# A change to a kernel

A Trainium2 kernel in Tile for eight cores. Each change is traced through the code before it is run; then its result is given, and at the end why.

## The inputs

From the reference program:

~~~python
kernel_name = 'mk_decoder_preln_d1_seqx_r4_8a57bb'
~~~

The reference program's inputs, by name, type and shape, before any split over the cores:

~~~text
x: bfloat16 [8, 100, 512]
ctx_2048: bfloat16 [8, 361, 512]
L0_attn_w_qkv: bfloat16 [1536, 512]
L0_attn_b_qkv: bfloat16 [1536]
L0_attn_w_out: bfloat16 [512, 512]
L0_attn_b_out: bfloat16 [512]
L0_xattn_Wq: bfloat16 [512, 512]
L0_xattn_bq: bfloat16 [512]
L0_xattn_Wk: bfloat16 [512, 512]
L0_xattn_bk: bfloat16 [512]
L0_xattn_Wv: bfloat16 [512, 512]
L0_xattn_bv: bfloat16 [512]
L0_xattn_Wo: bfloat16 [512, 512]
L0_xattn_bo: bfloat16 [512]
L0_ffn_gate_w: bfloat16 [8, 512]
L0_ffn_gate_b: bfloat16 [8]
L0_ffn_W1: bfloat16 [8, 256, 512]
L0_ffn_W2: bfloat16 [8, 512, 256]
L0_ffn_W3: bfloat16 [8, 256, 512]
L0_ffn_Ws1: bfloat16 [256, 512]
L0_ffn_Ws2: bfloat16 [512, 256]
L0_ffn_Ws3: bfloat16 [256, 512]
~~~

## The kernel

This version passes the check below.

~~~python
import math
import concourse.bass as bass
import concourse.tile as tile
from concourse import mybir
from concourse.kernels.custom_comms.mesh import tile_mesh_allgather_device
BF = mybir.dt.bfloat16
F32 = mybir.dt.float32
ALU = mybir.AluOpType
ACT = mybir.ActivationFunctionType
AX = mybir.AxisListType
ET = mybir.EngineType
T = 100
C = 361
CP = 363
D = 512
E = 8
NEG = -1.0e30
EPS = 1e-5
SC = 1.0 / math.sqrt(32.0)
KC = [(0, 121), (121, 120), (241, 120)]
BAT = ("core_a", "core_b", "hbm")
def input_shard_spec():
    return {"x": (BAT, None, None), "ctx_2048": (BAT, None, None)}
def kernel(tc, ins, outs):
    nc = tc.nc
    out = outs[0]
    ins = {k: (v[:] if len(v.shape) == 1 else v[:, :] if len(v.shape) == 2 else v[:, :, :]) for k, v in ins.items()}
    with (
        tc.sbuf_pool(name="w", bufs=1) as wp,
        tc.sbuf_pool(name="sb", bufs=1) as sb,
        tc.sbuf_pool(name="rot", bufs=2) as rot,
        tc.psum_pool(name="ps", bufs=1) as ps,
    ):
        ops = []
        def at(t, fn):
            ops.append((t, len(ops), fn))
        cnt = [0]
        def bk(shape, dt=F32):
            return pst("b", shape, dt, 6)
        def pst(tag, shape, dt=F32, bufs=1):
            cnt[0] += 1
            return ps.tile(shape, dt, name=f"{tag}{cnt[0]}", tag=tag, bufs=bufs)
        def mm(o, l, r, st, sp=False):
            nc.tensor.matmul(o, lhsT=l, rhs=r, start=st, stop=sp, skip_group_check=True)
        def rg(t, g):
            return t[32 * g : 32 * g + 32]
        def wtile(name, rows, cols):
            return wp.tile([128, cols // 128, rows], BF, name=name)
        P = {}
        with tc.manual_schedule(engines={ET.PE, ET.Activation, ET.DVE, ET.Pool, ET.SP}):
            x = sb.tile([T, D], BF, name="x")
            nc.sync.dma_start(out=x[:], in_=ins["x"][0])
            def wT(name, src, rows, cols, eng=nc.sync):
                t = wtile(name, rows, cols)
                eng.dma_start_transpose(out=t[:], in_=src)
                return t
            wk = wT("wk", ins["L0_attn_w_qkv"][512:1024, :], 512, 512)
            nc.scalar.preload_act_table_set("natural_log_exp_and_others")
            wq = wT("wq", ins["L0_attn_w_qkv"][0:512, :], 512, 512)
            ctx = sb.tile([121, 3, D], BF, name="ctx")
            wv = wT("wv", ins["L0_attn_w_qkv"][1024:1536, :], 512, 512)
            wo = wT("wo", ins["L0_attn_w_out"], 512, 512)
            xk = wT("xk", ins["L0_xattn_Wk"], 512, 512)
            xq = wT("xq", ins["L0_xattn_Wq"], 512, 512)
            xv = wT("xv", ins["L0_xattn_Wv"], 512, 512)
            xo = wT("xo", ins["L0_xattn_Wo"], 512, 512)
            ws1 = wT("ws1", ins["L0_ffn_Ws1"], 256, 512)
            ws3 = wT("ws3", ins["L0_ffn_Ws3"], 256, 512)
            ws2 = wT("ws2", ins["L0_ffn_Ws2"], 512, 256)
            w1, w3, w2 = [], [], []
            for e in range(0, E, 2):
                w1.append(wT(f"w1_{e}", ins["L0_ffn_W1"][e : e + 2].rearrange("e i d -> (e i) d"), 512, 512))
                w3.append(wT(f"w3_{e}", ins["L0_ffn_W3"][e : e + 2].rearrange("e i d -> (e i) d"), 512, 512))
                w2.append(wT(f"w2_{e}", ins["L0_ffn_W2"][e : e + 2].rearrange("e d i -> (e d) i"), 1024, 256))
            ident = sb.tile([128, 128], BF, name="ident")
            nc.gpsimd.memset(ident[:], 1.0)
            nc.gpsimd.affine_select(
                out=ident[:], in_=ident[:], compare_op=ALU.is_equal, fill=0.0, base=0,
                pattern=[[-1, 128]], channel_multiplier=1,
            )
            ones = sb.tile([128, 128], BF, name="ones")
            nc.vector.memset(ones[:], 1.0)
            zeros = sb.tile([128, D], BF, name="zeros")
            nc.vector.memset(zeros[:], 0.0)
            B1 = sb.tile([128, D], BF, name="B1")
            nc.vector.memset(B1[:], 0.0)
            B = sb.tile([128, D], BF, name="B")
            nc.vector.memset(B[:], 0.0)
            nc.gpsimd.dma_start(out=B1[0:3, :], in_=ins["L0_attn_b_qkv"].rearrange("(a n) -> a n", a=3))
            mkq = sb.tile([T, T], BF, name="mkq")
            nc.gpsimd.memset(mkq[:], 0.0)
            nc.gpsimd.affine_select(
                out=mkq[:], in_=mkq[:], compare_op=ALU.is_ge, fill=NEG, base=0,
                pattern=[[1, T]], channel_multiplier=-1,
            )
            ctxT = sb.tile([128, 4, CP], BF, name="ctxT")
            dw = sb.tile([T, 128], BF, name="dw")
            stdz = sb.tile([128, T], BF, name="stdz")
            mine = sb.tile([128, D], BF, name="mine")
            gw = sb.tile([8, D], BF, name="gw")
            gb = sb.tile([T, E], BF, name="gb")
            def ctxload(j):
                o, n = KC[j]
                nc.gpsimd.dma_start(out=ctx[0:n, j, :], in_=ins["ctx_2048"][0, o : o + n, :])
            def bload(row, nm):
                nc.gpsimd.dma_start(out=B[row : row + 1, :], in_=ins[nm].rearrange("(a n) -> a n", a=1))
            bload(3, "L0_attn_b_out")
            bload(5, "L0_xattn_bo")
            bload(32, "L0_xattn_bq")
            ctxload(0)
            nc.gpsimd.memset(ctxT[:], 0.0)
            ctxload(1)
            nc.gpsimd.memset(dw[:], 0.0)
            nc.gpsimd.memset(stdz[:], 0.0)
            nc.gpsimd.memset(mine[:], 0.0)
            ctxload(2)
            bvB = sb.tile([121, D], BF, name="bvB")
            nc.gpsimd.dma_start(out=bvB[:], in_=ins["L0_xattn_bv"].partition_broadcast(121))
            nc.gpsimd.dma_start(out=gw[:], in_=ins["L0_ffn_gate_w"])
            nc.gpsimd.dma_start(out=gb[:], in_=ins["L0_ffn_gate_b"].partition_broadcast(T))
            bm4 = sb.tile([128, 4], F32, name="bm4")
            nc.vector.tensor_reduce(
                out=bm4[:], in_=ident[:].rearrange("p (g c) -> p g c", g=4), axis=AX.X, op=ALU.add
            )
            bm = sb.tile([128, 4, T], BF, name="bm")
            nc.vector.tensor_copy(out=bm[:], in_=bm4[:].unsqueeze(2).to_broadcast([128, 4, T]))
            sel8 = sb.tile([128, 8, 128], BF, name="sel8")
            nc.vector.tensor_copy(out=sel8[:], in_=ident[:, 0:8].unsqueeze(2).to_broadcast([128, 8, 128]))
            st = sb.tile([T, 6], F32, name="st")
            mv = sb.tile([T, 2], F32, name="mv")
            l1 = sb.tile([T, 1], F32, name="l1")
            rs1 = sb.tile([T, 1], F32, name="rs1")
            xn = sb.tile([T, D], BF, name="xn")
            xT = sb.tile([128, 4, T], BF, name="xT")
            def f():
                nc.vector.bn_stats(out=st[:], in_=x[:])
                nc.vector.bn_aggr(out=mv[:], in_=st[:])
                nc.scalar.activation(l1[:], mv[:, 1:2], ACT.Ln, bias=EPS)
                nc.scalar.activation(rs1[:], l1[:], ACT.Exp, scale=-0.5)
                nc.vector.tensor_scalar(
                    out=xn[:], in0=x[:], scalar1=mv[:, 0:1], scalar2=rs1[:], op0=ALU.subtract, op1=ALU.mult
                )
                for hf in range(2):
                    pt = bk([128, 2, T], BF)
                    for k in range(2):
                        kk = 2 * hf + k
                        nc.tensor.transpose(pt[:, k, :], xn[:, 128 * kk : 128 * kk + 128], ident[0:T, 0:T])
                    if hf:
                        nc.scalar.copy(xT[:, 2:4], pt[:])
                    else:
                        nc.vector.tensor_copy(out=xT[:, 0:2], in_=pt[:])
            at(2.2, f)
            def warm(n, w=400):
                if "warm" not in P:
                    P["warm"] = pst("y", [128, D])
                for _ in range(n):
                    mm(P["warm"][:, 0:w], zeros[:, 0:128], zeros[:, 0:w], True, True)
            at(0.5, lambda: warm(7))
            at(5.75, lambda: warm(2))
            at(5.95, lambda: warm(1))
            at(6.15, lambda: warm(1))
            at(6.3, lambda: warm(1))
            qz = sb.tile([128, 4, 4, T], BF, name="qz")
            kT = sb.tile([128, 4, T], BF, name="kT")
            pT = sb.tile([T, 4, 4, T], BF, name="pT")
            v = sb.tile([T, D], BF, name="v")
            def kproj():
                pk = bk([128, 4, T])
                for c in range(4):
                    for k in range(4):
                        mm(pk[:, c, :], wk[:, k, 128 * c : 128 * c + 128], xT[:, k, :], k == 0, k == 3)
                nc.scalar.copy(kT[:], pk[:])
            def qproj(c):
                pq = bk([128, T])
                for k in range(4):
                    mm(pq[:], wq[:, k, 128 * c : 128 * c + 128], xT[:, k, :], k == 0)
                mm(pq[:], B1[:, 128 * c : 128 * c + 128], sel8[:, 0, 0:T], False, True)
                nc.vector.tensor_tensor(
                    out=qz[:, c], in0=pq[:].unsqueeze(1).to_broadcast([128, 4, T]), in1=bm[:], op=ALU.mult
                )
            def sview(c):
                return P["s", c][:]
            def smask(c):
                P["s", c] = bk([T, 4, T])
                mm(sview(c), ident[0:T, 0:T], mkq[:].unsqueeze(1).to_broadcast([T, 4, T]), True)
            def sself(c):
                mm(sview(c), kT[:, c, :], qz[:, c], False, True)
                nc.scalar.activation(pT[:, c], sview(c), ACT.Exp, scale=SC)
            def vproj(i):
                if i == 0:
                    P["v"] = bk([T, D])
                if i < 4:
                    mm(P["v"][:], xT[:, i, :], wv[:, i, :], i == 0)
                else:
                    mm(P["v"][:], sel8[:, 2, 0:T], B1[:], False, True)
                    nc.vector.tensor_copy(out=v[:], in_=P["v"][:])
            for c in range(4):
                at(2.0 + 0.01 * c, lambda c=c: smask(c))
            at(4.8, kproj)
            at(5.70, lambda: qproj(0))
            at(5.80, lambda: qproj(1))
            at(5.90, lambda: qproj(2))
            at(6.00, lambda: sself(0))
            at(6.10, lambda: qproj(3))
            at(6.20, lambda: sself(1))
            at(6.40, lambda: sself(2))
            at(6.50, lambda: (vproj(0), vproj(1)))
            at(6.60, lambda: sself(3))
            at(6.70, lambda: (vproj(2), vproj(3)))
            at(6.75, lambda: vproj(4))
            def f():
                XT = P["XT"] = pst("xt", [128, 4, T])
                for o in range(4):
                    mm(XT[:, o, :], x[:, 128 * o : 128 * o + 128], ident[0:T, 0:T], o == 0)
                for o in range(4):
                    mm(XT[:, o, :], B[:, 128 * o : 128 * o + 128], sel8[:, 3, 0:T], False)
            at(9.45, f)
            aT = sb.tile([128, 4, T], BF, name="aT")
            def recip(p, on_act):
                S = P["S", p]
                r = P["r", p] = rot.tile([128, 2, T], F32, name="r", bufs=4)
                if on_act:
                    lr = rot.tile([128, 2, T], F32, name="lr")
                    nc.scalar.activation(lr[:], S[:], ACT.Ln)
                    nc.scalar.activation(r[:], lr[:], ACT.Exp, scale=-1.0)
                else:
                    nc.vector.reciprocal(r[:], S[:])
            def nmul(p, dst):
                nc.vector.tensor_tensor(
                    out=dst[:, 2 * p : 2 * p + 2, :], in0=P["U", p][:], in1=P["r", p][:], op=ALU.mult
                )
            def sum1(c):
                if c % 2 == 0:
                    P["S", c // 2] = bk([128, 2, T])
                for g in range(4):
                    mm(rg(P["S", c // 2], g)[:, c % 2, :], ones[0:T, 0:32], pT[:, c, g, :], True, True)
            def pv1(c):
                if c % 2 == 0:
                    P["U", c // 2] = bk([128, 2, T])
                for g in range(4):
                    h = 4 * c + g
                    mm(rg(P["U", c // 2], g)[:, c % 2, :], v[:, 32 * h : 32 * h + 32], pT[:, c, g, :], True, True)
            def out1(c):
                for o in range(4):
                    mm(P["XT"][:, o, :], wo[:, c, 128 * o : 128 * o + 128], aT[:, c, :], False, c == 3)
            at(6.55, lambda: (sum1(0), sum1(1)))
            at(6.61, lambda: recip(0, True))
            at(6.76, lambda: (sum1(2), sum1(3)))
            at(6.77, lambda: recip(1, True))
            for c in range(4):
                at(10.0 + 0.1 * c, lambda c=c: pv1(c))
                if c % 2:
                    at(10.01 + 0.1 * c, lambda c=c: nmul(c // 2, aT))
                at(10.7 + 0.1 * c, lambda c=c: out1(c))
            k2 = sb.tile([128, 4, CP], BF, name="k2")
            v2 = sb.tile([121, 3, D], BF, name="v2")
            def ctxtr(j):
                o, n = KC[j]
                p = bk([128, 4, 122], BF)
                for k in range(4):
                    nc.tensor.transpose(p[:, k, 0:n], ctx[0:n, j, 128 * k : 128 * k + 128], ident[0:n, 0:n])
                if j < 2:
                    nc.vector.tensor_copy(out=ctxT[:, :, 121 * j : 121 * j + n], in_=p[:, :, 0:n])
                else:
                    nc.scalar.copy(ctxT[:, :, 121 * j : 121 * j + n], p[:, :, 0:n])
            at(9.47, lambda: ctxtr(0))
            at(10.3, lambda: ctxtr(1))
            at(10.63, lambda: ctxtr(2))
            def k2proj(c):
                p = bk([128, CP])
                for k in range(4):
                    mm(p[:], xk[:, k, 128 * c : 128 * c + 128], ctxT[:, k, :], k == 0, k == 3)
                if c in (1, 2):
                    nc.scalar.copy(k2[:, c, :], p[:])
                else:
                    nc.vector.tensor_copy(out=k2[:, c, :], in_=p[:])
            at(11.3, lambda: k2proj(0))
            at(11.6, lambda: k2proj(1))
            at(11.8, lambda: k2proj(2))
            def v2proj(j, k):
                if k == 0:
                    P["v2", j] = bk([121, D])
                p = P["v2", j]
                mm(p[:], ctxT[:, k, 121 * j : 121 * j + 121], xv[:, k, :], k == 0, k == 3)
                if k == 3:
                    nc.vector.tensor_tensor(out=v2[:, j, :], in0=p[:], in1=bvB[:], op=ALU.add)
            xb = [sb.tile([128, 4, T], BF, name=f"xb{i}") for i in range(2)]
            xcT = [sb.tile([128, 4, T], BF, name=f"xcT{i}") for i in range(2)]
            sq = [sb.tile([128, 4, T], BF, name=f"sq{i}") for i in range(2)]
            ln = [sb.tile([128, T], F32, name=f"ln{i}") for i in range(2)]
            rstd = [sb.tile([128, T], F32, name=f"rstd{i}") for i in range(2)]
            mrep = [sb.tile([128, T], BF, name=f"mrep{i}") for i in range(2)]
            onesd = sb.tile([128, 128], BF, name="onesd")
            at(1.0, lambda: nc.gpsimd.memset(onesd[:], 1.0 / D))
            msq = [sb.tile([128, T], F32, name=f"msq{i}") for i in range(2)]
            var = [sb.tile([128, T], F32, name=f"var{i}") for i in range(2)]
            def lnA(i):
                XT = P["XT"]
                mp = P["mp"] = bk([128, T])
                for hf in range(2):
                    hs = slice(2 * hf, 2 * hf + 2)
                    nc.scalar.copy(xb[i][:, hs], XT[:, hs])
                    nc.vector.tensor_tensor(out=sq[i][:, hs], in0=xb[i][:, hs], in1=xb[i][:, hs], op=ALU.mult)
                    for o in (2 * hf, 2 * hf + 1):
                        mm(mp[:], onesd[:], xb[i][:, o, :], o == 0, o == 3)
                nc.scalar.copy(mrep[i][:], mp[:])
                nc.scalar.activation(msq[i][:], mp[:], ACT.Square)
            def lnB(i):
                ss = bk([128, T])
                for o in range(4):
                    mm(ss[:], onesd[:], sq[i][:, o, :], o == 0, o == 3)
                nc.vector.tensor_tensor(out=var[i][:], in0=ss[:], in1=msq[i][:], op=ALU.subtract)
                nc.vector.tensor_scalar(out=var[i][:], in0=var[i][:], scalar1=0.0, scalar2=None, op0=ALU.max)
                nc.scalar.activation(ln[i][:], var[i][:], ACT.Ln, bias=EPS)
                nc.scalar.activation(rstd[i][:], ln[i][:], ACT.Exp, scale=-0.5)
                nc.vector.tensor_tensor(
                    out=xcT[i][:], in0=xb[i][:], in1=mrep[i][:].unsqueeze(1).to_broadcast([128, 4, T]), op=ALU.subtract
                )
            rm = sb.tile([128, 4, T], F32, name="rm")
            qz2 = sb.tile([128, 4, 4, T], BF, name="qz2")
            pT2 = sb.tile([121, 12, 4, T], BF, name="pT2")
            aT2 = sb.tile([128, 4, T], BF, name="aT2")
            at(11.5, lambda: lnA(0))
            def f():
                lnB(0)
                nc.scalar.activation(stdz[32:33, :], ln[0][32:33, :], ACT.Exp, scale=0.5)
                nc.vector.tensor_tensor(
                    out=rm[:], in0=bm[:], in1=rstd[0][:].unsqueeze(1).to_broadcast([128, 4, T]), op=ALU.mult
                )
            at(11.7, f)
            def q2proj(c):
                pq = bk([128, T])
                for k in range(4):
                    mm(pq[:], xq[:, k, 128 * c : 128 * c + 128], xcT[0][:, k, :], k == 0)
                mm(pq[:], B[:, 128 * c : 128 * c + 128], stdz[:], False, True)
                nc.vector.tensor_tensor(
                    out=qz2[:, c], in0=pq[:].unsqueeze(1).to_broadcast([128, 4, T]), in1=rm[:], op=ALU.mult
                )
            def xs(n):
                c, j = divmod(n, 3)
                s = bk([121, 4, T])
                mm(s[:], k2[:, c, 121 * j : 121 * j + 121], qz2[:, c], True, True)
                nc.scalar.activation(pT2[:, n], s[:], ACT.Exp, scale=SC)
            def pv2(c):
                if c % 2 == 0:
                    P["U", c // 2] = bk([128, 2, T])
                for j, (_, n) in enumerate(KC):
                    for g in range(4):
                        h = 4 * c + g
                        mm(
                            rg(P["U", c // 2], g)[:, c % 2, :], v2[0:n, j, 32 * h : 32 * h + 32],
                            pT2[0:n, 3 * c + j, g, :], j == 0, j == 2,
                        )
            def sum2(c):
                if c % 2 == 0:
                    P["S", c // 2] = bk([128, 2, T])
                for j, (_, n) in enumerate(KC):
                    for g in range(4):
                        mm(
                            rg(P["S", c // 2], g)[:, c % 2, :], ones[0:n, 0:32], pT2[0:n, 3 * c + j, g, :], j == 0, j == 2
                        )
            def out2(c):
                if c == 0:
                    for o in range(4):
                        mm(P["XT"][:, o, :], B[:, 128 * o : 128 * o + 128], sel8[:, 5, 0:T], False)
                for o in range(4):
                    mm(P["XT"][:, o, :], xo[:, c, 128 * o : 128 * o + 128], aT2[:, c, :], False, c == 3)
            V = [(lambda j=j, k=k: v2proj(j, k)) for j in range(3) for k in range(4)]
            X = [(lambda n=n: xs(n)) for n in range(12)]
            seq = [
                *[(lambda c=c: q2proj(c)) for c in range(4)],
                X[0], lambda: k2proj(3), X[1], X[2], V[0], X[3], V[1], X[4], V[2], V[3], X[5],
                lambda: sum2(0), V[4], X[6], V[5], V[6], X[7], V[7], X[8], lambda: sum2(1), lambda: recip(0, False),
                V[8], V[9], X[9], V[10], V[11], X[10], X[11], lambda: sum2(2), lambda: (pv2(0), pv2(1)), lambda: nmul(0, aT2),
                lambda: sum2(3), lambda: recip(1, True), lambda: pv2(2), lambda: out2(0), lambda: out2(1), lambda: pv2(3),
                lambda: nmul(1, aT2), lambda: out2(2), lambda: out2(3),
            ]
            for i, fn in enumerate(seq):
                at(15.0 + 0.01 * i, fn)
            def yinit():
                y = P["y"] = pst("y", [T, D])
                mm(y[:], ident[0:T, 0:T], x[:], True)
                mm(y[:], sel8[:, 3, 0:T], B[:], False)
                mm(y[:], sel8[:, 5, 0:T], B[:], False)
            at(7.5, yinit)
            at(21.95, lambda: [mm(P["y"][:], aT[:, c, :], wo[:, c, :], False) for c in range(4)])
            at(22.05, lambda: [mm(P["y"][:], aT2[:, c, :], xo[:, c, :], False) for c in range(4)])
            x2T = sb.tile([128, 4, T], BF, name="x2T")
            at(21.9, lambda: lnA(1))
            def f():
                lnB(1)
                for hf in range(2):
                    nc.vector.tensor_tensor(
                        out=x2T[:, 2 * hf : 2 * hf + 2, :], in0=xcT[1][:, 2 * hf : 2 * hf + 2, :],
                        in1=rstd[1][:].unsqueeze(1).to_broadcast([128, 2, T]), op=ALU.mult,
                    )
            at(22.0, f)
            gwT = sb.tile([128, 4, 8], BF, name="gwT")
            def f():
                pg = bk([128, 4, 8], BF)
                for k in range(4):
                    nc.tensor.transpose(pg[:, k, :], gw[0:8, 128 * k : 128 * k + 128], ident[0:8, 0:8])
                nc.scalar.copy(gwT[:], pg[:])
            at(11.0, f)
            gm = sb.tile([T, 1], F32, name="gm")
            ge = sb.tile([T, E], F32, name="ge")
            gs = sb.tile([T, 1], F32, name="gs")
            gr = sb.tile([T, 1], F32, name="gr")
            sc = sb.tile([T, E], F32, name="sc")
            bi = sb.tile([T, E], F32, name="bi")
            top = sb.tile([T, 8], F32, name="top")
            dwT = sb.tile([128, T], BF, name="dwT")
            dwB = sb.tile([128, E, T], BF, name="dwB")
            def gate():
                pl = bk([128, 512])
                for k in range(4):
                    mm(pl[0:T, 0:E], x2T[:, k, :], gwT[:, k, :], k == 0, k == 3)
                nc.vector.tensor_reduce(out=gm[:], in_=pl[0:T, 0:E], axis=AX.X, op=ALU.max, negate=True)
                nc.scalar.activation(ge[:], pl[0:T, 0:E], ACT.Exp, bias=gm[:], accum_out=gs[:])
                nc.scalar.preload_act_table_set("silu_and_others")
                nc.vector.reciprocal(gr[:], gs[:])
                nc.vector.tensor_scalar(out=sc[:], in0=ge[:], scalar1=gr[:], scalar2=None, op0=ALU.mult)
                nc.vector.tensor_tensor(out=bi[:], in0=sc[:], in1=gb[:], op=ALU.add)
                nc.vector.max(out=top[:], in_=bi[:])
                nc.vector.scalar_tensor_tensor(
                    out=dw[:, 0:E], in0=bi[:], scalar=top[:, 1:2], in1=sc[:], op0=ALU.is_ge, op1=ALU.mult
                )
            at(23.0, gate)
            def gate2():
                pd = bk([128, T], BF)
                nc.tensor.transpose(pd[:], dw[:], ident[0:T, 0:T])
                nc.vector.tensor_copy(out=dwT[:], in_=pd[:])
                for hf in range(2):
                    pb = bk([128, 4, T])
                    for e in range(4):
                        mm(pb[:, e, :], sel8[:, 4 * hf + e, :], dwT[:], True, True)
                    nc.vector.tensor_copy(out=dwB[:, 4 * hf : 4 * hf + 4, :], in_=pb[:])
            def wts(i):
                if i == 0:
                    return ws1, ws3, 0, ws2, 0
                e = i - 1
                return w1[e // 2], w3[e // 2], 256 * (e % 2), w2[e // 2], 512 * (e % 2)
            def up(i):
                a1, a3, c0, _, _ = wts(i)
                hp = P["hp", i] = bk([128, 4, T])
                for q in range(4):
                    w = a1 if q < 2 else a3
                    for k in range(4):
                        mm(hp[:, q, :], w[:, k, c0 + 128 * (q % 2) : c0 + 128 * (q % 2) + 128], x2T[:, k, :], k == 0, k == 3)
            def actf(i):
                hp = P["hp", i]
                sl = rot.tile([128, 2, T], BF, name="sl", bufs=3)
                nc.scalar.activation(sl[:], hp[:, 0:2, :], ACT.Silu)
                hT = P["hT", i] = rot.tile([128, 2, T], BF, name="hT", bufs=3)
                if i == 0:
                    nc.vector.tensor_tensor(out=hT[:], in0=sl[:], in1=hp[:, 2:4, :], op=ALU.mult)
                else:
                    t2 = rot.tile([128, 2, T], BF, name="t2", bufs=3)
                    nc.vector.tensor_tensor(
                        out=t2[:], in0=hp[:, 2:4, :], in1=dwB[:, i - 1, :].unsqueeze(1).to_broadcast([128, 2, T]),
                        op=ALU.mult,
                    )
                    nc.vector.tensor_tensor(out=hT[:], in0=sl[:], in1=t2[:], op=ALU.mult)
            def down(i):
                _, _, _, a2, d0 = wts(i)
                for q in range(2):
                    mm(P["y"][:], P["hT", i][:, q, :], a2[:, q, d0 : d0 + 512], False, i == 8 and q == 1)
            at(23.5, lambda: up(0))
            at(23.6, lambda: up(1))
            at(23.7, lambda: actf(0))
            at(24.5, gate2)
            at(24.6, lambda: actf(1))
            at(24.7, lambda: up(2))
            at(24.8, lambda: down(0))
            for i in range(2, 9):
                at(25.0 + i, lambda i=i: actf(i))
                if i < 8:
                    at(25.1 + i, lambda i=i: up(i + 1))
                at(25.2 + i, lambda i=i: down(i - 1))
            at(35.0, lambda: down(8))
            def f():
                nc.vector.tensor_copy(out=mine[0:T, 0:256], in_=P["y"][:, 0:256])
                nc.scalar.copy(mine[0:T, 256:512], P["y"][:, 256:512])
            at(36.0, f)
            for _, _, fn in sorted(ops, key=lambda z: z[:2]):
                fn()
        every = sb.tile([128, 8, D], BF, name="every")
        tile_mesh_allgather_device(tc, every[:], mine[:], "R p f -> S p R f", replica_groups=[list(range(8))])
        nc.sync.dma_start(out=out.rearrange("b s d -> s b d"), in_=every[0:T, :, :])
~~~

## The check

Each version is built for the chip and then run in the instruction-level simulator with its race detector on. The run must end, and the outputs must be finite and agree with the reference within bounds. A version can fail by a data race, a semaphore race, a deadlock, NaN or inf, wrong values, a read of memory that it has not written, or a refusal by the build. The simulator fills memory that was never written with NaN and refuses most reads of bytes that still belong to an earlier tile. Tile gives a tile its slot at its first write; tiles of one tag take their slots in the order in which the code first writes them, while other ready work may be reordered; a deadlock over slots is found when the kernel is built. The race detector takes semaphore waits and drains, with what follows from them, as order. Queue order serves between TensorE's matmuls and transposes, except in the row-tile case below; on another engine it does not order a compute instruction's write after an earlier compute instruction's read, whatever the distance. It also counts as data races, when nothing orders them, two engines on one PSUM bank and 32-partition quadrant, reads included; two matmuls from different row tiles of one tiling mode into one bank and quadrant; and two Pool instructions in which different Q7 cores both read or both write the same 16 partitions, the cores being counted from each operand's start partition. A wait on an engine's compute instruction covers its earlier compute instructions. Most reads of SBUF or PSUM bytes last written under another tensor's name are refused, padding included.

## Change 1, to the kernel above

~~~diff
--- before.py
+++ after.py
@@ -16,6 +16,7 @@
 E = 8
 NEG = -1.0e30
 EPS = 1e-5
+LIMIT = 40.0
 SC = 1.0 / math.sqrt(32.0)
 KC = [(0, 121), (121, 120), (241, 120)]
 BAT = ("core_a", "core_b", "hbm")
@@ -216,6 +217,12 @@
                     mm(XT[:, o, :], B[:, 128 * o : 128 * o + 128], sel8[:, 3, 0:T], False)
             at(9.45, f)
             aT = sb.tile([128, 4, T], BF, name="aT")
+            G = sb.tile([128, 2, T], F32, name="G")
+            at(0.6, lambda: nc.gpsimd.memset(G[:], 0.0))
+            def guard(lr):
+                nc.gpsimd.scalar_tensor_tensor(
+                    out=G[:], in0=lr[:], scalar=0.0, in1=G[:], op0=ALU.abs_max, op1=ALU.max
+                )
             def recip(p, on_act):
                 S = P["S", p]
                 r = P["r", p] = rot.tile([128, 2, T], F32, name="r", bufs=4)
@@ -223,6 +230,7 @@
                     lr = rot.tile([128, 2, T], F32, name="lr")
                     nc.scalar.activation(lr[:], S[:], ACT.Ln)
                     nc.scalar.activation(r[:], lr[:], ACT.Exp, scale=-1.0)
+                    guard(lr)
                 else:
                     nc.vector.reciprocal(r[:], S[:])
             def nmul(p, dst):
@@ -426,6 +434,24 @@
                     out=dw[:, 0:E], in0=bi[:], scalar=top[:, 1:2], in1=sc[:], op0=ALU.is_ge, op1=ALU.mult
                 )
             at(23.0, gate)
+            gmax = sb.tile([128, 1], F32, name="gmax")
+            gok = sb.tile([128, 1], BF, name="gok")
+            gcnt = sb.tile([1, 1], mybir.dt.int32, name="gcnt")
+            def guard_ln():
+                lr = rot.tile([128, 2, T], F32, name="lr")
+                nc.scalar.activation(lr[:], P["r", 0][:], ACT.Ln)
+                guard(lr)
+            at(22.9, guard_ln)
+            def guard_end():
+                nc.vector.tensor_reduce(out=gmax[:], in_=G[:].rearrange("p a t -> p (a t)"), axis=AX.X, op=ALU.max)
+                nc.vector.tensor_scalar(out=gok[:], in0=gmax[:], scalar1=LIMIT, scalar2=None, op0=ALU.is_lt)
+                pc = bk([128, 512])
+                mm(pc[0:1, 0:1], gok[:], ones[:, 0:1], True, True)
+                nc.vector.tensor_copy(out=gcnt[:], in_=pc[0:1, 0:1])
+            at(25.95 + 1, guard_end)
+            def guard_load():
+                P["n_ok"] = nc.values_load(gcnt[0:1, 0:1], min_val=0, max_val=128)
+            at(28.95, guard_load)
             def gate2():
                 pd = bk([128, T], BF)
                 nc.tensor.transpose(pd[:], dw[:], ident[0:T, 0:T])
@@ -484,6 +510,144 @@
             at(36.0, f)
             for _, _, fn in sorted(ops, key=lambda z: z[:2]):
                 fn()
+        def exact():
+            def layernorm_T(src, nme, dst):
+                st = sb.tile([T, 6], F32, name=f"fst{nme}")
+                mv = sb.tile([T, 2], F32, name=f"fmv{nme}")
+                ln = sb.tile([T, 1], F32, name=f"fln{nme}")
+                rs = sb.tile([T, 1], F32, name=f"frs{nme}")
+                xn = sb.tile([T, D], BF, name=f"fxn{nme}")
+                nc.vector.bn_stats(out=st[:], in_=src)
+                nc.vector.bn_aggr(out=mv[:], in_=st[:])
+                nc.scalar.activation(ln[:], mv[:, 1:2], ACT.Ln, bias=EPS)
+                nc.scalar.activation(rs[:], ln[:], ACT.Exp, scale=-0.5)
+                nc.vector.tensor_scalar(
+                    out=xn[:], in0=src, scalar1=mv[:, 0:1], scalar2=rs[:], op0=ALU.subtract, op1=ALU.mult
+                )
+                p = bk([128, 4, T], BF)
+                for k in range(4):
+                    nc.tensor.transpose(p[:, k, :], xn[:, 128 * k : 128 * k + 128], ident[0:T, 0:T])
+                nc.vector.tensor_copy(out=dst[:], in_=p[:])
+            def projT(dst, w, src, bias=None, hot=None):
+                p = bk([128, 4, T])
+                for c in range(4):
+                    for k in range(4):
+                        mm(p[:, c, :], w[:, k, 128 * c : 128 * c + 128], src[:, k, :], k == 0, k == 3 and bias is None)
+                    if bias is not None:
+                        mm(p[:, c, :], bias[:, 128 * c : 128 * c + 128], hot, False, True)
+                nc.vector.tensor_copy(out=dst[:], in_=p[:])
+            def proj(w, src, hot, bias):
+                p = bk([T, D])
+                for k in range(4):
+                    mm(p[:], src[:, k, :], w[:, k, :], k == 0)
+                mm(p[:], hot, bias[:], False, True)
+                return p
+            def normalize(U, S, nme):
+                r = sb.tile([128, 4, T], F32, name=f"fr{nme}")
+                nc.vector.reciprocal(r[:], S[:])
+                a = sb.tile([128, 4, T], BF, name=f"fa{nme}")
+                nc.vector.tensor_tensor(out=a[:], in0=U[:], in1=r[:], op=ALU.mult)
+                return a
+            nc.scalar.preload_act_table_set("natural_log_exp_and_others")
+            mqk = sb.tile([T, T], BF, name="fmqk")
+            nc.gpsimd.memset(mqk[:], 0.0)
+            nc.gpsimd.affine_select(
+                out=mqk[:], in_=mqk[:], compare_op=ALU.is_ge, fill=NEG, base=0,
+                pattern=[[-1, T]], channel_multiplier=1,
+            )
+            ind4 = sb.tile([128, 4], F32, name="find4")
+            nc.vector.tensor_reduce(
+                out=ind4[:], in_=ident[:].rearrange("p (g c) -> p c g", g=4)[:, 0:4, :], axis=AX.X, op=ALU.add
+            )
+            sel = sb.tile([128, 4, 128], BF, name="fsel")
+            nc.vector.tensor_copy(out=sel[:], in_=ind4[:].unsqueeze(2).to_broadcast([128, 4, 128]))
+            hot32 = sb.tile([128, T], BF, name="fhot")
+            nc.gpsimd.memset(hot32[:], 0.0)
+            nc.gpsimd.memset(hot32[32:33, :], 1.0)
+            nm = sb.tile([T, 128], BF, name="fnm")
+            nc.vector.memset(nm[:], 0.0)
+            nm2 = sb.tile([T, 128], BF, name="fnm2")
+            nc.vector.memset(nm2[:], 0.0)
+            xT = sb.tile([128, 4, T], BF, name="fxT")
+            layernorm_T(x[:], "1", xT)
+            qT = sb.tile([128, 4, T], BF, name="fqT")
+            kT = sb.tile([128, 4, T], BF, name="fkT")
+            projT(qT, wq, xT, B1, sel8[:, 0, 0:T])
+            projT(kT, wk, xT, B1, sel8[:, 1, 0:T])
+            pv = proj(wv, xT, sel8[:, 2, 0:T], B1)
+            v = sb.tile([T, D], BF, name="fv")
+            nc.scalar.copy(v[:], pv[:])
+            for g in range(4):
+                s1 = bk([T, 4, T])
+                mm(s1[:], ident[0:T, 0:T], mqk[:].unsqueeze(1).to_broadcast([T, 4, T]), True)
+                for c in range(4):
+                    mm(s1[:, c, :], rg(qT, g)[:, c, :], rg(kT, g)[:, c, :], False, True)
+                nc.vector.tensor_reduce(
+                    out=nm[:, 32 * g : 32 * g + 4], in_=s1[:], axis=AX.X, op=ALU.max, negate=True
+                )
+            pn = bk([128, T], BF)
+            nc.tensor.transpose(pn[:], nm[:], ident[0:T, 0:T])
+            nmT = sb.tile([128, T], BF, name="fnmT")
+            nc.vector.tensor_copy(out=nmT[:], in_=pn[:])
+            U = pst("xt", [128, 4, T])
+            S = pst("y", [128, 4, T])
+            for g in range(4):
+                s2 = bk([T, 4, T])
+                mm(s2[:], ident[0:T, 0:T], mkq[:].unsqueeze(1).to_broadcast([T, 4, T]), True)
+                for c in range(4):
+                    mm(s2[:, c, :], rg(kT, g)[:, c, :], rg(qT, g)[:, c, :], False)
+                    mm(s2[:, c, :], rg(sel, g)[:, c, 0:T], rg(nmT, g), False, True)
+                pg = rot.tile([T, 4, T], BF, name="fpT")
+                nc.scalar.activation(pg[:], s2[:], ACT.Exp, scale=SC)
+                for c in range(4):
+                    h = 4 * c + g
+                    mm(rg(U, g)[:, c, :], v[:, 32 * h : 32 * h + 32], pg[:, c, :], True, True)
+                    mm(rg(S, g)[:, c, :], ones[0:T, 0:32], pg[:, c, :], True, True)
+            po = proj(wo, normalize(U, S, "1"), sel8[:, 3, 0:T], B)
+            x1 = sb.tile([T, D], F32, name="fx1")
+            nc.vector.tensor_tensor(out=x1[:], in0=po[:], in1=x[:], op=ALU.add)
+            x1T = sb.tile([128, 4, T], BF, name="fx1T")
+            layernorm_T(x1[:], "2", x1T)
+            q2 = sb.tile([128, 4, T], BF, name="fq2")
+            projT(q2, xq, x1T, B, hot32[:])
+            U2 = pst("xt", [128, 4, T])
+            S2 = pst("y", [128, 4, T])
+            for c in range(4):
+                for g in range(4):
+                    s = bk([T, C])
+                    mm(s[:], rg(q2, g)[:, c, :], rg(k2, g)[:, c, 0:C], True, True)
+                    nc.vector.tensor_reduce(
+                        out=nm2[:, 32 * g + c : 32 * g + c + 1], in_=s[:], axis=AX.X, op=ALU.max, negate=True
+                    )
+                pn = bk([128, T], BF)
+                nc.tensor.transpose(pn[:], nm2[:], ident[0:T, 0:T])
+                nT = rot.tile([128, T], BF, name="fnT")
+                nc.vector.tensor_copy(out=nT[:], in_=pn[:])
+                for g in range(4):
+                    h = 4 * c + g
+                    for j, (o, n) in enumerate(KC):
+                        s = bk([121, T])
+                        mm(s[0:n], rg(k2, g)[:, c, o : o + n], rg(q2, g)[:, c, :], True)
+                        mm(s[0:n], rg(sel, g)[:, c, 0:n], rg(nT, g), False, True)
+                        pg = rot.tile([121, T], BF, name="fpT2", bufs=4)
+                        nc.scalar.activation(pg[0:n], s[0:n], ACT.Exp, scale=SC)
+                        mm(rg(U2, g)[:, c, :], v2[0:n, j, 32 * h : 32 * h + 32], pg[0:n], j == 0, j == 2)
+                        mm(rg(S2, g)[:, c, :], ones[0:n, 0:32], pg[0:n], j == 0, j == 2)
+            po = proj(xo, normalize(U2, S2, "2"), sel8[:, 5, 0:T], B)
+            x2 = sb.tile([T, D], F32, name="fx2")
+            nc.vector.tensor_tensor(out=x2[:], in0=po[:], in1=x1[:], op=ALU.add)
+            layernorm_T(x2[:], "3", x2T)
+            gate()
+            gate2()
+            P["y"] = pst("y", [T, D])
+            mm(P["y"][:], zeros[:, 0:T], zeros[:], True)
+            for i in range(9):
+                up(i)
+                actf(i)
+                down(i)
+            nc.vector.tensor_tensor(out=mine[0:T, :], in0=P["y"][:], in1=x2[:], op=ALU.add)
+        with tc.If(P["n_ok"] != 128, preferred_fallthrough_block=False):
+            exact()
         every = sb.tile([128, 8, D], BF, name="every")
         tile_mesh_allgather_device(tc, every[:], mine[:], "R p f -> S p R f", replica_groups=[list(range(8))])
         nc.sync.dma_start(out=out.rearrange("b s d -> s b d"), in_=every[0:T, :, :])
~~~

### Trace

1. Hunks in order.
 - `LIMIT = 40.0`: a constant.
 - `G` [128,2,T] F32 in `sb`, a Pool memset at 0.6, and `guard(lr)`, a Pool `scalar_tensor_tensor` in place on `G`.
 - `recip`: adds `guard(lr)` on the `on_act` path; tag `lr`, two slots.
 - `gmax`, `gok`, `gcnt`; `guard_ln` at 22.9 (fourth `lr` tile, reads `P["r", 0]`); `guard_end` at 26.95 (one more PSUM tile of tag `b`); `guard_load` at 28.95 (a register from `gcnt`).
 - `exact()`: a full recomputation inside `tc.If(P["n_ok"] != 128, ...)`, with tags `b`, `xt`, `y`, new `sb` tiles, rot tags `fpT`, `fnT`, `fpT2`, ending in a write of `mine`.

2. First write of `G`. `at(0.6, lambda: nc.gpsimd.memset(G[:], 0.0))` sorts before 6.61, the first `recip(0, True)`. Pool then runs guard 1 (6.61), guard 2 (6.77), guard 3 (`recip(1, True)` in `seq`, after 15.3) and guard 4 (22.9). Each reads and writes all 128 partitions from partition 0, so core k always holds partitions 16k to 16k+15. No two different cores meet on a group of 16. The dependency of each guard on the previous one is a RAW and WAW on a tracked tile.

3. Operand legality of the guard: `lr` and `G` are both SBUF F32, the scalar is an immediate, and no PSUM operand reaches Pool. The Trainium skill does not say whether Pool carries `scalar_tensor_tensor` with `abs_max`; nothing printed refuses it. This stays as a residual build risk.

4. Slots of `lr`. Tiles: self 0, self 1, cross 1, `guard_ln`. Two slots. Cross 1 needs self 0 released by the Ln's reader (the Exp) and by guard 1. Guard 1 stands in Pool's queue after `onesd`'s memset (1.0) and depends only on the ScalarE Ln and on `G`'s memset. ScalarE's third Ln waits on Pool, and Pool waits for nothing later on ScalarE. There is no cycle.

5. Is `P["r", 0]` still valid at 22.9? Tag `r` has `bufs=4` and is written for self 0, self 1, cross 0 and cross 1: four tiles, four slots, none reused. The key `("r", 0)` then names cross 0, from `recip(0, False)`. ln(1/S) has the magnitude of ln S, so all four sum tiles are covered.

6. Activation tables. `guard_ln` at 22.9 stands before `gate` at 23.0, which preloads `silu_and_others` only after its Exp. The Ln therefore falls in the same phase as `lnB(1)`. No extra function appears after the Silu set.

7. `guard_end`. `G` flattened gives 200 columns; max goes into `gmax` F32. `gok` = 1.0 per partition with max below 40. The matmul has lhsT [128,1] and rhs `ones[:, 0:1]`, so `pc[0:1, 0:1]` is the count, with start set. Only that element is read, by DVE, into int32 `gcnt`. Count 128 is exact in fp32.

8. PSUM turn of `pc`. Tag `b` from `gate` on: pl 1, hp0 2, hp1 3, pd 4, pb 5, pb 6, hp2 7, pc 8, hp3 9. Tile 8 takes the slot of tile 2, read by `actf(0)` at 23.7; tile 9 takes that of tile 4, read by the DVE copy in `gate2` at 24.5; `pc` itself is read by the DVE copy in `guard_end`, traced before hp8, tile 14. Each release is traced earlier than its user. The DVE copy and the PE write of `pc` are a tracked pair in one tile. Banks: 6 + `xt` + `y` = 8, as before.

9. `guard_load` at 28.95 comes after 26.95. It reads 4 bytes of `gcnt` written under that name. Engines reaching the load wait for DVE's copy, which depends on PE and Pool work issued earlier; nothing before it depends on instructions behind it. The bound 0 to 128 holds.

10. Is the branch taken? Every row of `S` is written: four groups of 32 outputs over all T columns and c%2 of 0 and 1. Self sums include the unmasked diagonal. Ln of a sum reaching 40 would require a scaled score near 35 or more; the layer-normed activations make that improbable, although the drawing of inputs is not printed. With normal inputs n_ok is 128 and the body is skipped, leaving `mine` from `f` at 36.0.

11. Should the body run, is there a fault? `nc.gpsimd.memset(hot32[:], 0.0)` then `nc.gpsimd.memset(hot32[32:33, :], 1.0)`: partition 32 is core 2's in the first and, counted from the start partition, core 0's in the second. That is a write pair by different cores, safe only with a wait between. A same-tile WAW is tracked, but whether it becomes a wait on one engine is not shown. It matters only on the taken path, since the simulator's detector sees executed instructions.

12. Build of the body, traced regardless. Row tiles: in `s1` the mask matmul uses K=100 (a full-height tile) and the four others use row group g only, so no two row tiles of one mode meet. Cross `s` likewise uses one g. `U` and `S` get column tile g each. Sizes: [T,4,T] F32 is 1600 bytes; [T,C] is 1444; [T,D] is 2048. One bank each.

13. Start flags: `U2` for (c,g) opens at j=0 and closes at j=2 before quadrant g sees another start. A later c clears bits, not data. `s1` opens with one full-width start and then accumulates.

14. Values: `ind4[p, c]` is 1 where p mod 32 = c, so `sel` picks row 32g+c of `nmT`, where `nm[:, 32g+c]` was transposed to. `mqk` keeps query ≥ key. Bias rows 0, 1, 2, 3, 5, 32 match the loads. The subtraction's bf16 rounding cancels between `U` and `S`.

15. Slots in the body: `U`/`S` end at `normalize`, then `U2`/`S2`, then `P["y"]`, in written order. Only a few `b` tiles live together. Names such as `xT`, `kT`, `v` are local and assigned before use. `tensor_reduce` into bf16 `nm` is a max, not a sum; the add into `ind4` goes to F32. A low-precision refusal of the max would be needed to break the build, and no printed line shows one. New SBUF is roughly 23 KiB on about 162 KiB, clear of 208.

16. Weighing. No certain fault was found on the executed path. The riskiest new access is the in-place Pool update of `G` and its read by DVE, closed by the memset at 0.6 and the tracked chain into `gmax`. Remaining doubt, in order: a build refusal of a new Pool form, of the bf16 max, or of the conditional; then the `hot32` pair if the branch is taken. The forecast is that the version passes.

Verdict before the run: it passes the check (chance of passing: 70 in 100).

### Result

The version was refused by the build.

~~~text
ValueError: I-356: Engine Pool is invalid for TensorScalarPtr instruction. Must be DVE. A scalar_tensor_tensor runs only on the Vector engine (DVE), and the compiler refuses the program. Use nc.vector.scalar_tensor_tensor
~~~

## Trying a fix

The message says that a `scalar_tensor_tensor` runs only on DVE and that Pool is invalid for the resulting `TensorScalarPtr` instruction. Step 3 raised this form as a build doubt but left it open. The only such Pool call is in change 1's `guard(lr)`, beginning `nc.gpsimd.scalar_tensor_tensor(`. All four guards pass through it: three from `recip(..., True)` and one from `guard_ln`. The gate's own `scalar_tensor_tensor` is already on `nc.vector`, and the other Pool calls are memsets, `affine_select` and DMAs. The repair tried here puts the guard's instruction on DVE. Changing the helper mends every call and keeps the running maximum of the logarithms' magnitudes; the Pool memset of `G` may stay.

~~~diff
--- before.py
+++ after.py
@@ -221,5 +221,5 @@
             at(0.6, lambda: nc.gpsimd.memset(G[:], 0.0))
             def guard(lr):
-                nc.gpsimd.scalar_tensor_tensor(
+                nc.vector.scalar_tensor_tensor(
                     out=G[:], in0=lr[:], scalar=0.0, in1=G[:], op0=ALU.abs_max, op1=ALU.max
                 )
~~~

The refused engine and instruction pair disappears. On DVE, each guard follows a ScalarE Ln whose inputs need only earlier DVE work, so the added waits, including those for the two `lr` slots, close no cycle. Both tensor inputs are SBUF F32 from partition 0, and no space is added. The remaining risk is a second build refusal that the first hid: `abs_max`, the register load, the bf16 maximum in `exact`, or the conditional. A pass is more likely than not. Chance of passing: 66 in 100.

The patched version stopped with an error in the simulator.

~~~text
concourse.bass_interp.WorkerFailure: Worker process crashed during simulation: 1 (exit code 1), 2 (exit code 1), 3 (exit code 1), 4 (exit code 1), 5 (exit code 1), 6 (exit code 1), 7 (exit code 1), 8 (exit code 1)
Worker 1 raised NotImplementedError: DVE TensorScalarPtr wait:S[Pool_88]>=9 out=[dt.float32@G_212_set:[[200, 128], [1, 200]]] in=[dt.float32@lr_353_set:[[200, 128], [1, 200]], 0, dt.float32@G_212_set:[[200, 128], [1, 200]]] op0=AluOpType.abs_max reverse0=False op1=AluOpType.max reverse1=False apply_transpose=False is_tensor_scalar_addr=False is_scalar_tensor_tensor=True is_tensor_tensor_scan=False negate_second_output=False  update:S[DVE_88]++1 layer=timed_kernel: abs_max has no VectorE implementation on trn2 (neuron-cc rejects it); use GpSimd
(The other workers' errors are in this exception's `raised`, and on stderr.)
~~~

### A second try, on top of the first

The first try's cause was right but its patch fell short. The DVE form is no longer refused by the build, and the run now stops on the operator that the patch carried over. Worker 1 names `op0=AluOpType.abs_max` in an instruction with output `G` and inputs `lr` and `G`, and says that `abs_max` has no VectorE implementation. The printed text leaves out the other workers' errors. Change 1's `guard` joins two halves that no one engine takes: `scalar_tensor_tensor` needs DVE, while this message sends `abs_max` to GpSimd. The repair tried here keeps the magnitude using DVE operators. Since |a| = max(a, -a), folding first `lr` and then its negation into `G` leaves the same running maximum. This needs no scratch tile and no second engine. `abs_max` is printed nowhere else.

~~~diff
--- before.py
+++ after.py
@@ -221,7 +221,8 @@
             at(0.6, lambda: nc.gpsimd.memset(G[:], 0.0))
             def guard(lr):
-                nc.vector.scalar_tensor_tensor(
-                    out=G[:], in0=lr[:], scalar=0.0, in1=G[:], op0=ALU.abs_max, op1=ALU.max
-                )
+                for sign in (1.0, -1.0):
+                    nc.vector.scalar_tensor_tensor(
+                        out=G[:], in0=lr[:], scalar=sign, in1=G[:], op0=ALU.mult, op1=ALU.max
+                    )
             def recip(p, on_act):
                 S = P["S", p]
~~~

Multiply and maximum replace the rejected operator. Multiplying by 1 or -1 is exact, and `G` starts at zero, so the two instructions give the maximum magnitude. Four guards become eight DVE instructions; each reads the tracked result of the one before. Slot releases still come after ScalarE's Ln and close no cycle. No memory is added. Remaining risks are `guard_end`, the register load and the branch, which the run had not reached. Chance of passing: 77 in 100.

The patched version passed the check.

The run confirms that the guard builds and simulates; whether the branch ran is not shown, and nothing ran on a chip. The patch cures the fault for the check and keeps the magnitude test, but gives up guarding on Pool, beside DVE. On a taken branch, the `hot32` pair is safe only if a wait stands between its two memsets, and the run does not show whether one does. "The DVE form is no longer refused" is inexact: Pool's was. "each reads the tracked result" fails for the first instruction, which reads Pool's memset.

## Why change 1 failed

Two rules decide the case, the first for change 1 and the second for the first patch, and both come from the messages. A fused `scalar_tensor_tensor` may be issued to the Vector engine alone, whatever the memory, dtypes and shapes of its operands. The operator inside is judged separately: the absolute maximum has no form on that engine on trn2. Changing the engine prefix satisfies the first rule and breaks the second. The repaired guard satisfies both with multiply and maximum.

Before the change, `gate` held the only such fused call. It was issued through `nc.vector`, with `ALU.is_ge` and `ALU.mult`, and no line used `abs_max`.

On a chip. The build refuses this version, so no program exists and nothing reaches a chip.

The trace in hindsight. Step 3 went wrong. It reached the deciding line, checked that `lr` and `G` are SBUF F32, and then, since "nothing printed refuses it", carried the call only as a residual build risk. That treats silence as permission. The printed code offered a warning: the kernel's only earlier `scalar_tensor_tensor` is `nc.vector.scalar_tensor_tensor`, while its Pool work is `memset`, `affine_select` and DMAs, so the Pool form had no precedent. `abs_max` had none on any engine. Step 16 did rank "a new Pool form" first among its doubts, yet forecast a pass.

Step 10 considered only a sum that is too large; the magnitude also catches sums of e^-40 and below. That omission did not affect this result.

The bf16 max of step 15 and the conditional stand unchanged in the patched version, so neither was refused.

To carry over. When a change adds a compute call under `nc.gpsimd`, check that Pool supports that particular instruction, not just that its operands lie in SBUF. A fused `scalar_tensor_tensor` is refused there by the build. When such a call moves to another engine, check its operators again: `abs_max` failed on DVE, whereas multiply and maximum passed.
